# A change to a kernel

A Trainium2 kernel in raw Bass. Each change is traced through the code before it is run; then its result is given, and at the end why.

## The inputs

From the reference program:

~~~python
kernel_name = 'mk_sandwich_d1_jaxref_r4_cadaa4'
_drawn_inputs = setup_inputs
def setup_inputs(seed: int=0):
    np.random.seed(seed)
    _w = jnp.asarray
    def _L0_attn_setup():
        import math
        import jax, jax.numpy as jnp
        import numpy as np
        D_MODEL = 512
        NUM_HEADS = 16
        D_HEAD = D_MODEL // NUM_HEADS
        THETA = 10000.0
        def _rope_tables(seq_len, d_head):
            idx = jnp.arange(0, d_head, 2, dtype=jnp.float32)
            inv_freq = THETA ** (-idx / d_head)
            angles = jnp.arange(seq_len, dtype=jnp.float32)[:, None] * inv_freq[None, :]
            return (jnp.cos(angles), jnp.sin(angles))
        def _apply_rope(x, cos, sin):
            B, H, S, d = x.shape
            xp = x.reshape(B, H, S, d // 2, 2)
            xe, xo = (xp[..., 0], xp[..., 1])
            rot = jnp.stack([xe * cos - xo * sin, xe * sin + xo * cos], axis=-1)
            return rot.reshape(B, H, S, d)
        key = jax.random.key(seed)
        k_x, k_q, k_k, k_v, k_o = jax.random.split(key, 5)
        std = math.sqrt(2.0 / (D_MODEL + D_MODEL))
        x = jax.random.normal(k_x, (4, 512, D_MODEL), dtype=jnp.float32)
        Wq = jax.random.normal(k_q, (D_MODEL, D_MODEL), dtype=jnp.float32) * std
        Wk = jax.random.normal(k_k, (D_MODEL, D_MODEL), dtype=jnp.float32) * std
        Wv = jax.random.normal(k_v, (D_MODEL, D_MODEL), dtype=jnp.float32) * std
        Wo = jax.random.normal(k_o, (D_MODEL, D_MODEL), dtype=jnp.float32) * std
        return {'x': x, 'Wq': Wq, 'Wk': Wk, 'Wv': Wv, 'Wo': Wo}
    _L0_attn_in = _L0_attn_setup()
    def _L0_ffn_setup():
        import jax, jax.numpy as jnp
        import numpy as np
        E = 64
        K = 8
        D = 512
        F = 128
        FS = 128
        key = jax.random.key(seed)
        ks = jax.random.split(key, 9)
        s = 0.02
        return {'x': jax.random.normal(ks[0], (2, 256, D), jnp.float32), 'router_w': jax.random.normal(ks[1], (E, D), jnp.float32) * s, 'Wg': jax.random.normal(ks[2], (E, F, D), jnp.float32) * s, 'Wu': jax.random.normal(ks[3], (E, F, D), jnp.float32) * s, 'Wd': jax.random.normal(ks[4], (E, D, F), jnp.float32) * s, 'Wsg': jax.random.normal(ks[5], (FS, D), jnp.float32) * s, 'Wsu': jax.random.normal(ks[6], (FS, D), jnp.float32) * s, 'Wsd': jax.random.normal(ks[7], (D, FS), jnp.float32) * s, 'Wse': jax.random.normal(ks[8], (1, D), jnp.float32) * s}
    _L0_ffn_in = _L0_ffn_setup()
    _d = {'L0_attn_x': _L0_attn_in['x'], 'L0_attn_Wq': _L0_attn_in['Wq'], 'L0_attn_Wk': _L0_attn_in['Wk'], 'L0_attn_Wv': _L0_attn_in['Wv'], 'L0_attn_Wo': _L0_attn_in['Wo'], 'L0_ffn_router_w': _L0_ffn_in['router_w'], 'L0_ffn_Wg': _L0_ffn_in['Wg'], 'L0_ffn_Wu': _L0_ffn_in['Wu'], 'L0_ffn_Wd': _L0_ffn_in['Wd'], 'L0_ffn_Wsg': _L0_ffn_in['Wsg'], 'L0_ffn_Wsu': _L0_ffn_in['Wsu'], 'L0_ffn_Wsd': _L0_ffn_in['Wsd'], 'L0_ffn_Wse': _L0_ffn_in['Wse']}
    _x0 = _d['L0_attn_x']
    _d['L0_attn_x'] = jax.random.normal(jax.random.fold_in(jax.random.key(seed), 1), (4, 512, 512), dtype=_x0.dtype)
    del _x0
    return _d
def setup_inputs(seed=0):
    import zlib
    import numpy as np
    out = dict(_drawn_inputs(seed))
    spreads = {}
    factors = {}
    for name, (base, spread) in spreads.items():
        noise = np.random.default_rng([zlib.crc32(name.encode()), seed]).standard_normal(out[name].shape)
        drawn = base * np.exp(spread * noise) if base else spread * noise
        out[name] = jnp.asarray(drawn.astype(out[name].dtype))
    for name, factor in factors.items():
        out[name] = (out[name] * factor).astype(out[name].dtype)
    return out
~~~

## The kernel

This version passes the check below. Parts that the changes do not touch are left out, as marked.

~~~python
from contextlib import ExitStack
import numpy as np
import concourse.bass as bass
from concourse import mybir
FP32 = mybir.dt.float32
FP16 = mybir.dt.float16
INT32 = mybir.dt.int32
ACT = mybir.ActivationFunctionType
ALU = mybir.AluOpType
AX = mybir.AxisListType
P = 128
B, S, D = 4, 512, 512
H, DH = 16, 32
E, K, F = 64, 8, 128
THETA = 10000.0
EPS = 1e-5
TB = S // P
TILES = B * TB
DC = D // P
# ... lines 20 to 23 left out
GU = UNITS // G
GATEUP = 2 * F
MASKED = -1.0e38
SCALE = float(DH) ** -0.5
WCOLS = DC * GATEUP + D
NW = 8
# ... lines 30 to 36 stand in the diff
FIRST_STEPS = [("xt", 0), ("xt", 1), ("proj", 0), ("xt", 2), ("proj", 1), ("xt", 3), ("proj", 2), ("qkt", 0),
               ("proj", 3), ("qkt", 1), ("qkt", 2), ("qkt", 3)]
LAST_ON_DVE = (TILES - 3, TILES - 1)
LAST_ON_POOL = tuple(i for i in range(TILES) if i not in LAST_ON_DVE)
NORM_X_AT = (2 * GU + 13, 2 * GU + 15, 3 * GU + 1, 3 * GU + 3)
def misc_steps(g, s, last):
# ... lines 43 to 46 left out
def sandwich_kernel(nc, x, wqkv, wo, router, experts, rope, mask, headmask, ident, before, ones, upto, below,
                    steps, count, token, out):
    ctx = ExitStack()
    with ctx:
        def sb(name, shape, dtype=FP32):
            return ctx.enter_context(nc.sbuf_tensor(name, shape, dtype))
        def sem(name):
            return ctx.enter_context(nc.semaphore(name))
        x_sb = sb("x_sb", [P, TILES, D])
        attn_t = sb("attn_t", [P, TILES, G, P])
        x2_t = sb("x2_t", [P, DC, B * S])
        wo_sb = sb("wo_sb", [P, G, D])
        router_sb = sb("router_sb", [P, DC, E + 1])
        rope_sb = sb("rope_sb", [P, TB, 2 * DH])
        mask_sb = sb("mask_sb", [P, S])
# ... lines 62 to 67 left out
        steps_sb = sb("steps_sb", [E, TB * B])
        count_sb = sb("count_sb", [P, HIGH])
        count_h = sb("count_h", [P, HIGH], FP16)
        token_sb = sb("token_sb", [P, TILES])
        logits = sb("logits", [P, TILES, E + 1])
        stats = sb("stats", [P, TILES, 6])
        moments = sb("moments", [P, TILES, 2])
        rstd = sb("rstd", [P, TILES])
        small = sb("small", [P, 4, 8])
        top = sb("top", [P, TILES, K])
        rt = sb("rt", [P, 5, TILES])
        slot_i = sb("slot_i", [P, TILES, K], INT32)
        part_i = sb("part_i", [P, 2, TILES, K], INT32)
        low_1 = sb("low_1", [P, RING, P], FP16)
        high_1 = sb("high_1", [P, RING, HIGH], FP16)
        n_col = sb("n_col", [E, 4])
        n_cmp = sb("n_cmp", [E, TILES])
# ... lines 85 to 91 stand in the diff
        big = sb("big", [P, NW * WCOLS])
        wqkv_sb = big[:, 0:DC * G * QKV].rearrange("p (c g n) -> p c g n", c=DC, g=G)
        x_t = big[:, 6144:8192].rearrange("p (c n) -> p c n", c=DC)
        q_pad = big[:, 8192:12288].rearrange("p (a h n) -> p a h n", a=2, h=HG)
        w_ring = big[:, :].rearrange("p (r n) -> p r n", r=NW)
        work = sb("work", [P, 5120])
# ... lines 98 to 113 left out
        table_f = qkv_all[:, 2112:2112 + HIGH]
        table_z = qkv_all[:, 2112 + HIGH:2112 + 2 * HIGH]
        slot_f = work[:, 0:P].rearrange("p (t k) -> p t k", k=K)
        part_f = work[:, P:3 * P].rearrange("p (a t k) -> p a t k", a=2, k=K)
        n_rep = qkv_all[0:E, 2496:2496 + P]
        past_end = qkv_all[0:E, 2624:2624 + HIGH]
        prob_e = wo_sb[:, 0:2, :].rearrange("p a n -> p (a n)").rearrange("p (t e) -> p t e", e=E)
        prob_r = wo_sb[:, 2:4, :].rearrange("p a n -> p (a n)").rearrange("p (t e) -> p t e", e=E)
        slots = prob_r
        probs_t = x2_t[:, 0:2, :].rearrange("p c n -> p (c n)").rearrange("p (a k n) -> p a k n", a=8, k=TB)
        zeros = x2_t[:, 2:4, :]
# ... lines 125 to 137 stand in the diff
        av_bank = ps[:, 6, :]
        turn_bank = ps[:, 3, :]
        qkv_bank = ps[:, 7, :]
        NIN = 15
        s_in = [sem(f"s_in{i}") for i in range(NIN)]
        s_xin = [sem(f"s_xin{i}") for i in range(B)]
# ... lines 144 to 165 left out
        s_own = sem("s_own")
# ... lines 167 to 187 left out
        s_tables = sem("s_tables")
# ... lines 189 to 198 left out
        s_sy = sem("s_sy")
# ... lines 200 to 213 left out
        s_sum = sem("s_sum")
# ... lines 215 to 217 left out
        s_norm = sem("s_norm")
        s_fin = sem("s_fin")
        s_fin_dve = sem("s_fin_dve")
        s_out = sem("s_out")
        s_x2d = [sem(f"s_x2d{p}") for p in range(2)]
        s_combd = sem("s_combd")
# ... lines 224 to 230 stand in the diff
        out_v = out.rearrange("(t p) d -> p t d", p=P)
        sums_v = [r.rearrange("(t p) d -> p t d", p=P) for r in sum_rows]
        x2_v = x2_rows.rearrange("(t p) d -> p t d", p=P)
        LOADS = [(ident_sb[:, :], ident), (rope_sb[:, :, :], rope), (hmask_sb[:, :], headmask),
                 (mask_sb[:, :], mask), (wo_sb[:, :, :], wo), (router_sb[:, :, :], router),
                 (before_sb[:, :], before), (ones_sb[:, :], ones), (upto_sb[:, :], upto), (below_sb[:, :], below),
# ... lines 237 to 239 left out
        def every_batch(eng, body):
            with eng.Fori(0, B - 1) as b:
                body(b, False)
            body(B - 1, True)
# ... lines 244 to 248 left out
        def _(sp):
            sp.dma_start(x_sb[:, 0:TB, :], x_v[:, 0:TB, :]).then_inc(s_xin[0], 16)
            sp.dma_start(ident_sb[:, :], ident).then_inc(s_in[I_IDENT], 16)
            sp.dma_start(wqkv_sb[:, :, 0, :], wqkv[:, :, 0, :]).then_inc(s_in[I_WQKV0], 16)
            for i in (I_ROPE, I_HMASK, I_MASK):
                sp.dma_start(*LOADS[i]).then_inc(s_in[i], 16)
            sp.dma_start(wqkv_sb[:, :, 1:G, :], wqkv[:, :, 1:G, :]).then_inc(s_in[I_WQKV], 16)
            for b in range(1, B):
                sp.dma_start(x_sb[:, b * TB:(b + 1) * TB, :], x_v[:, b * TB:(b + 1) * TB, :]).then_inc(s_xin[b], 16)
            for i in range(I_WO, len(LOADS)):
                sp.dma_start(*LOADS[i]).then_inc(s_in[i], 16)
            sp.wait_ge(s_attn, B * G * TB)
            for r in range(NW - 1):
                sp.dma_start(w_ring[:, r, :], experts[r]).then_inc(s_wl[r], 16)
            sp.dma_start(w_ring[:, NW - 1, :], experts[E]).then_inc(s_ws, 16)
            for i in range(TILES):
                sp.wait_ge(s_x2, i + 1)
                sp.dma_start(x2_v[:, i, 0:D], xn[:, i % 2, :]).then_inc(s_x2d[i % 2], 16)
            sp.wait_ge(s_comb, 1)
            with nc.allow_non_contiguous_dma(reason="64 weights beside each row"):
                sp.dma_start(x2_v[:, :, D:XROW], prob_e).then_inc(s_combd, 16)
            sp.wait_ge(s_sdn, TILES)
            sp.dma_start(w_ring[:, NW - 1, :], experts[NW - 1]).then_inc(s_wl[NW - 1], 16)
            for r in range(NW):
                sp.wait_ge(s_wl[r], 16)
                sp.sem_inc(s_ready, 1)
            sp.wait_ge(s_tables, 4)
            with sp.Fori(0, E // NW - 1) as j:
                for r in range(NW):
                    end = sp.value_load(ends_i[0:1, bass.ts(j * NW + r, 1)], min_val=1, max_val=HIGH)
                    sp.wait_ge(s_dn, end)
                    sp.dma_start(w_ring[:, r, :], experts[j * NW + (r + NW)]).then_inc(s_wl[r], 16)
                    if r >= 2:
                        sp.wait_ge(s_wl[r - 2], (j + 2) * 16)
                        sp.sem_inc(s_ready, 1)
                for r in range(NW - 2, NW):
                    sp.wait_ge(s_wl[r], (j + 2) * 16)
# ... lines 286 to 295 stand in the diff
                else:
                    sp.wait_ge(s_fin_dve, LAST_ON_DVE.index(i) + 1)
                sp.dma_start(out_v[:, i, :], x_sb[:, i, :]).then_inc(s_out, 16)
            sp.wait_ge(s_out, 16 * TILES)
        @block.gpsimd
        def _(pool):
            def rope_group_tile(i4, g, t):
# ... lines 303 to 311 left out
                pool.tensor_tensor(out=rope_cos[:, :].rearrange("p (h d) -> p h d", h=2 * HG), in0=heads,
                                   in1=cos, op=ALU.mult).then_inc(s_rtmp, 1)
                pool.tensor_tensor(out=sin_pair[:, :, :, 0], in0=pair[:, :, :, 1], in1=nsin,
                                   op=ALU.mult).then_inc(s_rtmp, 1)
                pool.tensor_tensor(out=sin_pair[:, :, :, 1], in0=pair[:, :, :, 0], in1=psin,
                                   op=ALU.mult).then_inc(s_rtmp, 1)
                pool.wait_ge(s_rtmp, (n + 1) * 3)
                pool.tensor_tensor(out=roped[:, t % 2, :], in0=rope_cos[:, :], in1=rope_sin[:, :],
                                   op=ALU.add).then_inc(s_rope, 1)
                pool.wait_ge(s_rope, n + 1)
            pool.memset(zeros, 0.0).then_inc(s_zero, 1)
            pool.wait_ge(s_in[I_ROPE], 16)
            for t in range(TB):
                if t >= 2:
                    pool.wait_ge(s_qkt_ps, t - 1)
                rope_group_tile(0, 0, t)
# ... lines 328 to 334 stand in the diff
            def batch(b, last):
                for g in range(1, G + (not last)):
                    for t in range(TB):
                        rope_group_tile(b * G, g, t)
            every_batch(pool, batch)
            for i in range(TILES):
                pool.wait_ge(s_stat, i + 1)
                pool.tensor_tensor(out=x_sb[:, i, :], in0=x_sb[:, i, :], in1=delta[:, i % 2, :],
                                   op=ALU.add).then_inc(s_x1, 1)
            for i in range(TILES):
                pool.wait_ge(s_up, i + 1)
                if i >= 2:
# ... lines 347 to 358 stand in the diff
            last_row = pool.to_reg(B * S - 1)
            for p in range(2):
                pool.wait_ge(s_x2d[p], 16 * (TILES // 2))
            pool.wait_ge(s_combd, 16)
# ... lines 363 to 369 stand in the diff
                    pool.wait_ge(s_xg_ps, t - DEEP + 1)
                    pool.wait_ge(s_weight, t - DEEP + 1)
                gather(t % DEEP)
            with pool.Fori(0, quads) as j:
                for c in range(DEEP):
                    t = j * DEEP + (c + 1)
                    pool.wait_ge(s_idx, t + (DEEP + 1))
                    pool.wait_ge(s_xg_ps, t + 1)
                    pool.wait_ge(s_weight, t + 1)
# ... lines 379 to 385 stand in the diff
            pool.wait_ge(s_scatter[0], (quads * 2 + 2) * 16)
            pool.sem_inc(s_issue, 1)
            scatter(0)
            for q in range(DEEP):
                pool.wait_ge(s_gather[q], (quads + (2 if q == 0 else 1)) * 16)
                pool.sem_inc(s_issue, 1)
            pool.wait_ge(s_xg_ps, quads * DEEP + 3)
# ... lines 393 to 405 stand in the diff
            def root(first, last, k):
                act.wait_ge(s_ln, k)
                act.activation(rstd[:, first * TB:last * TB], moments[:, first * TB:last * TB, 1],
                               ACT.Sqrt).then_inc(s_std, 1)
            root(0, 1, 1)
# ... lines 411 to 423 left out
            root(1, B, 3)
            def exp(b, u):
                act.wait_ge(s_masked, b * UNITS + (u + 1))
                n = (u % GU // HG + 1) * P
                act.activation(probs[:, u % 4, 0:n], s_bank[u % 3][:, 0:n], ACT.Exp, bias=neg_max[:, u % 4:u % 4 + 1],
# ... lines 429 to 456 left out
            for i in range(TILES + 5):
                if i < TILES:
                    act.wait_ge(s_var, attention_roots(i))
                    act.activation(small[:, i % 4, 2:3], small[:, i % 4, 1:2], ACT.Sqrt).then_inc(s_sq, 1)
                if 2 <= i < TILES + 2:
                    k = i - 2
# ... lines 463 to 469 stand in the diff
                    act.wait_ge(s_x2t_ps, k + 1)
                    act.activation(x2_t[:, :, bass.ts(k, P)], ps[:, 2 + k % 2, :].rearrange("p (c n) -> p c n", c=DC),
                                   ACT.Copy).then_inc(s_x2t, 1)
                if i >= 5:
                    k = i - 5
                    act.wait_ge(s_log_ps, k + 1)
                    act.activation(logits[:, k, :], ps[:, 4 + k % 2, 0:E + 1], ACT.Copy).then_inc(s_log, 1)
            act.wait_ge(s_neg, 1)
            for i in range(TILES):
                act.activation(prob_e[:, i, :], logits[:, i, 0:E], ACT.Exp, bias=rt[:, 0, i:i + 1],
                               accum_out=rt[:, 1, i:i + 1]).then_inc(s_e1, 1)
            act.activation(rt[:, 4, :], logits[:, :, E], ACT.Exp, scale=-1.0).then_inc(s_e1, 1)
            for i in range(TILES + 1):
                if i < TILES:
# ... lines 484 to 486 left out
                    act.activation(gate[:, i % 2, :], ps[:, 2 + i % 2, 0:F], ACT.Silu).then_inc(s_silu, 1)
                    act.activation(up_s[:, i % 2, :], ps[:, 2 + i % 2, F:GATEUP], ACT.Copy).then_inc(s_up, 1)
                if i >= 1:
                    k = i - 1
                    act.wait_ge(s_sht, k + 1)
                    act.activation(hidden_t[:, k % 2, :], ps[:, 4, 0:P], ACT.Copy).then_inc(s_shte, 1)
                    act.wait_ge(s_sdn, k + 1)
                    if k == 0:
# ... lines 495 to 501 stand in the diff
                act.wait_ge(s_xg_ps, t + 1)
                act.activation(rows_t[:, p, :, :], ps[:, p, :].rearrange("p (c n) -> p c n", c=DC),
                               ACT.Copy).then_inc(s_xg, 1)
            def silu(t, p):
                act.wait_ge(s_gu, t + 1)
                act.activation(gate[:, p, :], ps[:, 2 + p, 0:F], ACT.Silu).then_inc(s_gate, 1)
# ... lines 508 to 511 left out
            with act.Fori(0, quads) as j:
                for c in range(DEEP):
                    t = j * DEEP + (c + 1)
                    silu(t, (c + 1) % 2)
                    turned(t + 2, (c + 1) % 2)
            act.preload_act_table(ACT.Sqrt)
            for b in range(B):
                act.wait_ge(s_lnb, b + 1)
# ... lines 520 to 526 stand in the diff
            def xt(b4, t):
                pe.wait_ge(s_xn, b4 + t + 1)
                if t == 0 and not isinstance(b4, int):
                    pe.wait_ge(s_qkt, b4 * G)
                elif t > 0:
                    pe.wait_ge(s_xt, b4 + t)
# ... lines 533 to 610 left out
            pe.wait_ge(s_attn, B * G * TB)
            pe.wait_ge(s_in[I_WO], 16)
            pe.wait_ge(s_in[I_ROUTER], 16)
            def project(i):
                if i >= 2:
                    pe.wait_ge(s_stat, i - 1)
                for g in range(G):
                    mm = pe.matmul(ps[:, i % 2, :], attn_t[:, i, g, :], wo_sb[:, g, :], start=(g == 0), stop=(g == G - 1))
                mm.then_inc(s_y_ps, 1)
            def turn_x2(i):
# ... lines 621 to 623 left out
                for c in range(DC):
                    mm = pe.transpose(ps[:, 2 + i % 2, bass.ts(c, P)], xn[:, i % 2, bass.ts(c, P)], ident_sb[:, :])
                mm.then_inc(s_x2t_ps, 1)
            def route(i):
# ... lines 628 to 630 left out
                for c in range(DC):
                    mm = pe.matmul(ps[:, 4 + i % 2, 0:E + 1], x2_t[:, c, bass.ts(i, P)], router_sb[:, c, :],
# ... lines 633 to 641 left out
            def shared_up(i):
# ... lines 643 to 647 left out
                for c in range(DC):
                    mm = pe.matmul(ps[:, 2 + i % 2, 0:GATEUP], x2_t[:, c, bass.ts(i, P)],
                                   w_ring[:, NW - 1, c * GATEUP:(c + 1) * GATEUP], start=(c == 0), stop=(c == DC - 1))
                mm.then_inc(s_sgu, 1)
            def shared_turn(i):
# ... lines 653 to 657 left out
                pe.transpose(ps[:, 4, 0:P], hidden[:, i % 2, :], ident_sb[:, :]).then_inc(s_sht, 1)
            def shared_down(i):
                pe.wait_ge(s_shte, i + 1)
                if i >= 1:
                    pe.wait_ge(s_sy, i)
                pe.matmul(ps[:, 5, :], hidden_t[:, i % 2, :], w_ring[:, NW - 1, DC * GATEUP:WCOLS],
                          start=True, stop=True).then_inc(s_sdn, 1)
            tables = ps[:, 7, :]
# ... lines 666 to 669 left out
            def place_rows():
# ... lines 671 to 675 left out
                for half in range(2):
                    o = ps[:, half, :]
                    mine = chosen[:, 8 * half:8 * half + 8, :].rearrange("p t e -> p (t e)")
                    ahead = earlier[:, 8 * half:8 * half + 8, :].rearrange("p t e -> p (t e)")
# ... lines 680 to 684 left out
            def tile_rows():
                pe.wait_ge(s_cnt, 2)
                pe.matmul(tables[0:1, 96:96 + HIGH], ones_sb[0:E, 0:1], past_end, start=True, stop=True).then_inc(s_row_ps, 1)
            def fill_table(n):
                for m in range(n * K, (n + 1) * K):
                    pe.wait_ge(s_high, m + 1)
                    mm = pe.matmul(ps[:, 6, 0:HIGH], low_1[:, m % RING, :], high_1[:, m % RING, :],
                                   start=(m == 0), stop=(m == TILES * K - 1))
# ... lines 693 to 709 left out
                fill_table(n)
            def turn_rows(t, q, r):
                p = q % 2
                pe.wait_ge(s_gather[q], r)
                if not isinstance(t, int) or t >= 2:
                    pe.wait_ge(s_xg, t - 1)
# ... lines 716 to 722 stand in the diff
                return pe.snap(slots_at[k], min_val=0, max_val=NW - 1)
            def up(t, p, slot):
                pe.wait_ge(s_xg, t + 1)
                for c in range(DC):
                    mm = pe.matmul(ps[:, 2 + p, 0:GATEUP], rows_t[:, p, c, :], w_ring[:, slot, c * GATEUP:(c + 1) * GATEUP],
                                   start=(c == 0), stop=(c == DC - 1))
                mm.then_inc(s_gu, 1)
            def turn_hidden(t, p):
                pe.wait_ge(s_hid, t + 1)
                pe.transpose(ps[:, 4, 0:P], hidden[:, p, :], ident_sb[:, :]).then_inc(s_ht_ps, 1)
            def down(t, p, slot):
                pe.wait_ge(s_ht, t + 1)
                pe.matmul(ps[:, 5 + p, :], hidden_t[:, p, :], w_ring[:, slot, DC * GATEUP:WCOLS],
# ... lines 736 to 742 stand in the diff
            up(0, 0, slot_of(0))
            turn_rows(2, 2, 16)
            turn_hidden(0, 0)
            up(1, 1, slot_of(1))
            with pe.Fori(0, quads) as j:
                for c in range(DEEP):
# ... lines 749 to 754 left out
            down(quads * DEEP, 0, slot_of(0))
        @block.vector
        def _(dve):
            def moments_of_input(first, last):
                done, n, k = 2 * first * TB, (last - first) * TB, 2 * min(first, 1)
                for b in range(first, last):
                    dve.wait_ge(s_xin[b], 16)
                    for t in range(b * TB, (b + 1) * TB):
                        dve.bn_stats(stats[:, t, :], x_sb[:, t, :]).then_inc(s_moments, 1)
                dve.wait_ge(s_moments, done + n)
                for t in range(first * TB, last * TB):
                    dve.bn_aggr(moments[:, t, :], stats[:, t, :]).then_inc(s_moments, 1)
                dve.wait_ge(s_moments, done + 2 * n)
                variances = moments[:, first * TB:last * TB, 1]
                dve.tensor_scalar(variances, variances, EPS, None, ALU.add).then_inc(s_ln, 1)
# ... lines 770 to 774 left out
            def norm_x(b4, t):
# ... lines 776 to 778 left out
                dve.tensor_scalar(xn[:, t % 2, :], x_sb[:, m, :], moments[:, m, 0:1], rstd[:, bass.ts(m, 1)],
                                  ALU.subtract, ALU.mult).then_inc(s_xn, 1)
            def take_qkt(i4, g, t):
# ... lines 782 to 786 left out
                dve.tensor_tensor(out=q_pad[:, g % 2, :, bass.ts(t, P)], in0=q, in1=hm, op=ALU.mult).then_inc(s_qkt, 1)
# ... lines 788 to 792 left out
            moments_of_input(1, B)
            dve.wait_ge(s_in[I_MASK], 16)
            def masked(b, u):
# ... lines 796 to 799 left out
                dve.tensor_tensor_reduce(sc, sc, mask_sb[:, S - n:S], -SCALE, 3.0e38, ALU.add, ALU.min,
                                         neg_max[:, u % 4:u % 4 + 1]).then_inc(s_masked, 1)
            def normed(b, u):
# ... lines 803 to 806 left out
                dve.tensor_scalar(probs[:, k, 0:n], probs[:, k, 0:n], rden[:, k:k + 1], None, ALU.mult).then_inc(s_probs, 1)
# ... lines 808 to 825 left out
            dve.tensor_copy(count_h[:, :], count_sb[:, :]).then_inc(s_own, 1)
            own = [1]
            def step(ins):
                own[0] += 1
                ins.then_inc(s_own, 1)
                dve.wait_ge(s_own, own[0])
            def mark(ins):
                own[0] += 1
                ins.then_inc(s_own, 1)
                return own[0]
            for i in range(TILES + 3):
                a, b, r, c = i, i - 1, i - 2, i - 3
                if a < TILES:
                    dve.wait_ge(s_y_ps, a + 1)
                    stats_done = mark(dve.bn_stats(stats[:, a, :], ps[:, a % 2, :]))
# ... lines 841 to 844 left out
                if a < TILES:
                    small_a = small[:, a % 4, :]
                    dve.wait_ge(s_own, stats_done)
                    moments_done = mark(dve.bn_aggr(small_a[:, 0:2], stats[:, a, :]))
                if 0 <= b < TILES:
                    dve.wait_ge(s_own, inverse_b)
                    dve.tensor_scalar(delta[:, b % 2, :], ps[:, b % 2, :], small_b[:, 0:1], small_b[:, 3:4],
                                      ALU.subtract, ALU.mult).then_inc(s_stat, 1)
                if a < TILES:
                    dve.wait_ge(s_own, moments_done)
                    dve.tensor_scalar(small_a[:, 1:2], small_a[:, 1:2], EPS, None, ALU.add).then_inc(s_var, 1)
# ... lines 856 to 859 left out
                if 0 <= r < TILES:
                    dve.wait_ge(s_x1, r + 1)
                    stats_done = mark(dve.bn_stats(stats[:, r, :], x_sb[:, r, :]))
                if 0 <= c < TILES:
                    dve.wait_ge(s_own, inverse_c)
# ... lines 865 to 867 left out
                    dve.tensor_scalar(xn[:, c % 2, :], x_sb[:, c, :], small_c[:, 4:5], small_c[:, 7:8],
                                      ALU.subtract, ALU.mult).then_inc(s_x2, 1)
                if 0 <= r < TILES:
                    small_r = small[:, r % 4, :]
                    dve.wait_ge(s_own, stats_done)
                    step(dve.bn_aggr(small_r[:, 4:6], stats[:, r, :]))
                    dve.tensor_scalar(small_r[:, 5:6], small_r[:, 5:6], EPS, None, ALU.add).then_inc(s_var, 1)
            dve.wait_ge(s_log, TILES)
            step(dve.tensor_reduce(rt[:, 0, :], logits[:, :, 0:E], AX.X, ALU.max))
            dve.tensor_scalar(rt[:, 0, :], rt[:, 0, :], -1.0, None, ALU.mult).then_inc(s_neg, 1)
            dve.memset(earlier[:, 0, :], 0.0).then_inc(s_own, 1)
            own[0] += 1
            dve.wait_ge(s_e1, TILES + 1)
            step(dve.reciprocal(rt[:, 2, :], rt[:, 1, :]))
            step(dve.tensor_scalar(rt[:, 4, :], rt[:, 4, :], 1.0, None, ALU.add))
            dve.reciprocal(rt[:, 4, :], rt[:, 4, :]).then_inc(s_sigmoid, 1)
            def per_tile(a):
                return a.rearrange("p (t o) -> p t o", o=1).broadcast_to([P, TILES, E])
            step(dve.tensor_tensor(out=prob_e, in0=prob_e, in1=per_tile(rt[:, 2, :]), op=ALU.mult))
            for i in range(TILES):
                dve.max(top[:, i, :], prob_e[:, i, :]).then_inc(s_own, 1)
            own[0] += TILES
            dve.wait_ge(s_own, own[0])
            for i in range(TILES):
                dve.match_replace(prob_r[:, i, :], top[:, i, :], prob_e[:, i, :], -1.0).then_inc(s_own, 1)
            own[0] += TILES
            dve.wait_ge(s_own, own[0])
            step(dve.tensor_scalar(chosen, prob_r, -1.0, None, ALU.is_equal))
            for i in range(TILES):
                ins = dve.tensor_tensor(out=earlier[:, i + 1, :], in0=earlier[:, i, :], in1=chosen[:, i, :], op=ALU.add)
                if i < TILES - 1:
                    step(ins)
            ins.then_inc(s_route, 1)
            step(dve.tensor_reduce(rt[:, 3, :], top[:, :, :], AX.X, ALU.add))
            step(dve.reciprocal(rt[:, 3, :], rt[:, 3, :]))
            step(dve.tensor_tensor(out=prob_e, in0=prob_e, in1=chosen, op=ALU.mult))
            dve.tensor_tensor(out=prob_e, in0=prob_e, in1=per_tile(rt[:, 3, :]), op=ALU.mult).then_inc(s_comb, 1)
# ... lines 905 to 908 left out
            step(dve.tensor_copy(n_col[:, 0:1], ps[0:E, 7, 0:1]))
            step(dve.tensor_scalar(n_cmp[:, :], steps_sb[:, :], n_col[:, 0:1], None, ALU.is_lt))
            step(dve.tensor_reduce(n_col[:, 1:2], n_cmp[:, :], AX.X, ALU.add))
            step(dve.tensor_scalar(n_col[:, 1:2], n_col[:, 1:2], 1.0, None, ALU.max))
            dve.tensor_scalar(n_rep, ones_sb[0:E, :], n_col[:, 1:2], None, ALU.mult).then_inc(s_cnt, 1)
            dve.wait_ge(s_ends_ps, 1)
# ... lines 915 to 923 stand in the diff
                                         in0=ps[:, half, :].rearrange("p (t e) -> p t e", e=E), scalar=1.0,
                                         in1=chosen[:, 8 * half:8 * half + 8, :], op0=ALU.add,
                                         op1=ALU.mult).then_inc(s_own, 1)
            own[0] += 2
            dve.wait_ge(s_own, own[0])
            for i in range(TILES):
                dve.max(slot_f[:, i, :], slots[:, i, :]).then_inc(s_own, 1)
            own[0] += TILES
            dve.wait_ge(s_own, own[0])
            step(dve.tensor_scalar(slot_i[:, :, :], slot_f[:, :, :], -1.0, None, ALU.add))
            dve.tensor_scalar(part_i[:, 0], slot_i[:, :, :], P - 1, None, ALU.bitwise_and).then_inc(s_own, 1)
            dve.tensor_scalar(part_i[:, 1], slot_i[:, :, :], 7, None, ALU.logical_shift_right).then_inc(s_own, 1)
            own[0] += 2
            dve.wait_ge(s_own, own[0])
            step(dve.tensor_copy(part_f[:, :, :, :], part_i[:, :, :, :]))
            dve.wait_ge(s_row_ps, 1)
            tile_expert = ps[0:1, 7, 96:96 + HIGH]
            dve.memset(col_i[:, HIGH:COLS], E - 1).then_inc(s_own, 1)
            dve.memset(weights_i[:, HIGH:COLS], E).then_inc(s_own, 1)
# ... lines 943 to 954 stand in the diff
                    dve.wait_ge(s_one_used, m - RING + 1)
                dve.tensor_scalar(low_1[:, m % RING, :], count_h[:, 0:P], part_f[:, 0, t, k:k + 1], None, ALU.is_equal)
                dve.tensor_scalar(high_1[:, m % RING, :], count_h[:, :], part_f[:, 1, t, k:k + 1], token_sb[:, t:t + 1],
                                  ALU.is_equal, ALU.mult).then_inc(s_high, 1)
            dve.wait_ge(s_one_used, TILES * K)
            step(dve.tensor_copy(table_f, ps[:, 6, 0:HIGH]))
            step(dve.tensor_scalar(table_z, table_f, 0.0, float(B * S + 1), ALU.is_equal, ALU.mult))
            step(dve.scalar_tensor_tensor(out=token_i[:, 0:HIGH], in0=table_f, scalar=-1.0, in1=table_z,
                                          op0=ALU.add, op1=ALU.add))
            dve.memset(token_i[:, HIGH:COLS], B * S).then_inc(s_table, 1)
# ... lines 965 to 971 stand in the diff
                return dve.value_load(col_i[0:1, bass.ts(t, 1)], min_val=0, max_val=E - 1)
            def weight(t, q, r):
                col = expert_of(t)
                dve.wait_ge(s_gather[q], r)
                dve.tensor_scalar(wcol[:, q % 2:q % 2 + 1], rows[:, q, D:XROW][:, bass.ts(col, 1)], 1.0, None,
                                  ALU.mult).then_inc(s_weight, 1)
            def hide(t, p):
                dve.wait_ge(s_gate, t + 1)
                dve.wait_ge(s_weight, t + 1)
                dve.scalar_tensor_tensor(out=hidden[:, p, :], in0=gate[:, p, :], scalar=wcol[:, p:p + 1],
# ... lines 982 to 988 stand in the diff
                dve.wait_ge(s_ht_ps, t + 1)
                dve.tensor_scalar(hidden_t[:, p, :], ps[:, 4, 0:P], 1.0, None, ALU.mult).then_inc(s_ht, 1)
            for t in range(DEEP):
                stage_gather(t, t)
            weight(0, 0, 16)
            stage_gather(DEEP, 0)
            hide(0, 0)
# ... lines 996 to 1032 stand in the diff
                    dve.bn_aggr(moments[:, i, :], stats[:, i, :]).then_inc(s_own, 1)
                own[0] += TB
                dve.wait_ge(s_own, own[0])
                variances = moments[:, bass.ts(b, TB), 1]
                dve.tensor_scalar(variances, variances, EPS, None, ALU.add).then_inc(s_lnb, 1)
# ... lines 1038 to 1044 stand in the diff
    inv_freq = (np.float32(THETA) ** (-idx / np.float32(DH))).astype(np.float32)
    angles = np.arange(S, dtype=np.float32)[:, None] * inv_freq[None, :]
    cos, sin = np.cos(angles).astype(np.float32), np.sin(angles).astype(np.float32)
    rope = np.concatenate([np.repeat(cos, 2, axis=1), -sin, sin], axis=1)
    rope = np.ascontiguousarray(rope.reshape(TB, P, 2 * DH).transpose(1, 0, 2))
    mask = np.zeros((P, S), np.float32)
    mask[:, S - P:] = np.where(np.arange(P)[None, :] > np.arange(P)[:, None], MASKED, 0.0)
# ... lines 1052 to 1054 left out
    tables = {
# ... lines 1056 to 1061 left out
        "count": np.broadcast_to(np.arange(HIGH), (P, HIGH)),
# ... lines 1063 to 1065 left out
def kernel(L0_attn_x, L0_attn_Wq, L0_attn_Wk, L0_attn_Wv, L0_attn_Wo, L0_ffn_router_w, L0_ffn_Wg, L0_ffn_Wu,
# ... lines 1067 to 1078 left out
    arrays = {
        "x": np.asarray(L0_attn_x).reshape(B * S, D),
# ... lines 1081 to 1088 left out
    args = [nc.dram_tensor(n, a.shape, mybir.dt.from_np(a.dtype), kind="ExternalInput").ap() for n, a in arrays.items()]
    out = nc.dram_tensor("out", (B * S, D), FP32, kind="ExternalOutput").ap()
    sandwich_kernel(nc, *args, out)
    r = run_bass_kernel_spmd(nc, [arrays], core_ids=[0])
    return r.results[0]["out"].reshape(B, S, D)
~~~

## The check

Each version is built for the chip and then run in the instruction-level simulator with its race detector on. The run must end, and the outputs must be finite and agree with the reference within bounds. A version can fail by a data race, a semaphore race, a deadlock, NaN or inf, wrong values, a read of memory that it has not written, or a refusal by the build. The simulator fills memory that was never written with NaN and refuses most reads of bytes that still belong to an earlier tile.

## Change 1, to the kernel above

~~~diff
--- before.py
+++ after.py
@@ -30,7 +30,8 @@
 XROW = D + E
 HIGH = (B * S * K + E * (P - 1)) // P + 1
 RING = 8
-DEEP = 4
+DEEP = 6
+TABLES = 3
 COLS = HIGH + 2 * DEEP
 STEPS = {"proj": (1, 3, 6, 10), "qkt": (4, 6, 9, 13)}
 LAST_STEPS = {"xt": (0, 2, 4, 6), "proj": (2, 5, 8, 11), "qkt": (7, 9, 12, 15)}
@@ -85,7 +86,7 @@
         ends_i = sb("ends_i", [1, E], INT32)
         pairs_i = sb("pairs_i", [1, 2], INT32)
         weights_i = sb("weights_i", [1, COLS], INT32)
-        ring_i = sb("ring_i", [1, COLS // DEEP, 2 * DEEP], INT32)
+        ring_i = sb("ring_i", [1, COLS // DEEP, DEEP + 2], INT32)
         col_i = sb("col_i", [1, COLS], INT32)
         token_i = sb("token_i", [P, COLS], INT32)
         idx = sb("idx", [P, DEEP, 2], INT32)
@@ -125,13 +126,17 @@
         x2_flat = x2_t[:, :, :].rearrange("p c n -> p (c n)")
         rows = x2_flat[:, 0:DEEP * XROW].rearrange("p (a n) -> p a n", a=DEEP)
         y_sb = x2_flat[:, DEEP * XROW:DEEP * (XROW + D)].rearrange("p (a n) -> p a n", a=DEEP)
-        sums = x2_t[:, :, :].rearrange("p c n -> p (c n)").rearrange("p (a s t n) -> p a s t n", a=2, s=2, t=TB)
         y_shared = attn_t[:, :, :, :].rearrange("p t g n -> p t (g n)")
+        batch_sums = TABLES * TB * D
+        sums = [a.rearrange("p (s t n) -> p s t n", s=TABLES, t=TB) for a in (
+            big[:, 0:batch_sums], big[:, batch_sums:2 * batch_sums],
+            x2_t[:, :, :].rearrange("p c n -> p (c n)")[:, 0:batch_sums],
+            y_shared.rearrange("p t n -> p (t n)")[:, 0:batch_sums])]
         neg_max = sb("neg_max", [P, 4])
         den = sb("den", [P, 4])
         rden = sb("rden", [P, 4])
         x2_rows = nc.dram_tensor("x2_rows", (B * S, XROW), FP32).ap()
-        sum_rows = [nc.dram_tensor(f"sum_rows{p}", (B * S, D), FP32).ap() for p in range(2)]
+        sum_rows = [nc.dram_tensor(f"sum_rows{p}", (B * S, D), FP32).ap() for p in range(TABLES)]
         ps = ctx.enter_context(nc.psum_tensor("ps", [P, 8, 512], FP32))
         s_bank = [ps[:, i, :] for i in range(3)]
         pt_bank = [ps[:, 4 + i, :] for i in range(2)]
@@ -224,7 +229,7 @@
         s_wl = [sem(f"s_wl{r}") for r in range(NW)]
         s_ws = sem("s_ws")
         s_gather = [sem(f"s_gather{q}") for q in range(DEEP)]
-        s_scatter = [sem(f"s_scatter{p}") for p in range(2)]
+        s_scatter = [sem(f"s_scatter{p}") for p in range(TABLES)]
         s_sums = [sem(f"s_sums{p}") for p in range(4)]
         block = ctx.enter_context(nc.Block())
         x_v = x.rearrange("(t p) d -> p t d", p=P)
@@ -286,10 +291,8 @@
                     sp.sem_inc(s_ready, 1)
             sp.wait_ge(s_routed, 1)
             for b in range(B):
-                if b >= 2:
-                    sp.wait_ge(s_sum, (b - 1) * TB)
-                for p in range(2):
-                    sp.dma_start(sums[:, b % 2, p, :, :], sums_v[p][:, b * TB:(b + 1) * TB, :]).then_inc(s_sums[b], 16)
+                for p in range(TABLES):
+                    sp.dma_start(sums[b][:, p, :, :], sums_v[p][:, b * TB:(b + 1) * TB, :]).then_inc(s_sums[b], 16)
             for i in range(TILES):
                 if i in LAST_ON_POOL:
                     sp.wait_ge(s_fin, LAST_ON_POOL.index(i) + 1)
@@ -328,7 +331,7 @@
             pool.wait_ge(s_zero, 1)
             for b in range(1, B):
                 pool.wait_ge(s_xin[b], 16)
-            for p in range(2):
+            for p in range(1, TABLES):
                 for half in range(2):
                     pool.dma_start(sums_v[p][:, 8 * half:8 * half + 8, :],
                                    zeros.rearrange("p c n -> p (c n)").rearrange("p (t n) -> p t n", n=D)).then_inc(s_scatter[p], 16)
@@ -347,12 +350,16 @@
                     pool.wait_ge(s_sht, i - 1)
                 pool.tensor_tensor(out=hidden[:, i % 2, :], in0=gate[:, i % 2, :], in1=up_s[:, i % 2, :],
                                    op=ALU.mult).then_inc(s_shid, 1)
+            for half in range(2):
+                pool.wait_ge(s_sy, 8 * half + 8)
+                pool.dma_start(sums_v[0][:, 8 * half:8 * half + 8, :],
+                               y_shared[:, 8 * half:8 * half + 8, :]).then_inc(s_scatter[0], 16)
             def gather(q):
                 pool.indirect_dma_start(rows[:, q, :], None, x2_rows,
                                         bass.IndirectOffsetOnAxis(ap=idx[:, q, 0:1], axis=0), bounds_check=last_row,
                                         oob_is_err=False).then_inc(s_gather[q], 16)
             def scatter(q):
-                p = q % 2
+                p = q % TABLES
                 pool.indirect_dma_start(sum_rows[p], bass.IndirectOffsetOnAxis(ap=idx[:, q, 1:2], axis=0), y_sb[:, q, :],
                                         None, bounds_check=last_row, oob_is_err=False,
                                         compute_op=ALU.add).then_inc(s_scatter[p], 16)
@@ -363,7 +370,7 @@
             pool.wait_ge(s_sht, TILES)
             pool.wait_ge(s_shte, TILES)
             pool.wait_ge(s_tables, 4)
-            quads = pool.value_load(pairs_i[0:1, 1:2], min_val=(HIGH - TILES * 4) // DEEP, max_val=HIGH // DEEP)
+            quads = pool.value_load(pairs_i[0:1, 1:2], min_val=(B * S * K // P + DEEP - 2) // DEEP, max_val=(HIGH + DEEP - 2) // DEEP)
             for t in range(DEEP + 1):
                 pool.wait_ge(s_idx, t + 1)
                 if t >= DEEP:
@@ -379,7 +386,7 @@
                     pool.sem_inc(s_issue, 1)
                     gather((c + 1) % DEEP)
                     pool.wait_ge(s_y, t)
-                    pool.wait_ge(s_scatter[c % 2], (j * 2 + (c // 2 + 2)) * 16)
+                    pool.wait_ge(s_scatter[c % TABLES], (j * 2 + (c // TABLES + 2)) * 16)
                     pool.sem_inc(s_issue, 1)
                     scatter(c)
             pool.wait_ge(s_y, quads * DEEP + 1)
@@ -393,13 +400,13 @@
             pool.sem_inc(s_issue, 1)
             pool.wait_ge(s_weight, quads * DEEP + 2)
             pool.sem_inc(s_issue, 1)
-            for p in range(2):
-                pool.wait_ge(s_scatter[p], (quads * 2 + (3 - p)) * 16)
+            for p in range(TABLES):
+                pool.wait_ge(s_scatter[p], (quads * 2 + (3 if p == 0 else 2)) * 16)
                 pool.sem_inc(s_issue, 1)
             pool.sem_inc(s_routed, 1)
             for i in LAST_ON_POOL:
                 pool.wait_ge(s_norm, i + 1)
-                pool.tensor_tensor(out=x_sb[:, i, :], in0=x_sb[:, i, :], in1=y_shared[:, i, :],
+                pool.tensor_tensor(out=x_sb[:, i, :], in0=x_sb[:, i, :], in1=sums[i // TB][:, 0, i % TB, :],
                                    op=ALU.add).then_inc(s_fin, 1)
         @block.scalar
         def _(act):
@@ -463,7 +470,7 @@
                     act.wait_ge(s_var, residual_roots(k))
                     act.activation(small[:, k % 4, 6:7], small[:, k % 4, 5:6], ACT.Sqrt).then_inc(s_sq, 1)
                 if i == 4:
-                    for p in range(2):
+                    for p in range(1, TABLES):
                         act.wait_ge(s_scatter[p], 32)
                 if 4 <= i < TILES + 4:
                     k = i - 4
@@ -495,7 +502,7 @@
                         act.wait_ge(s_sigmoid, 1)
                     act.activation(y_shared[:, k, :], ps[:, 5, :], ACT.Copy, scale=rt[:, 4, k:k + 1]).then_inc(s_sy, 1)
             act.wait_ge(s_tables, 4)
-            quads = act.value_load(pairs_i[0:1, 1:2], min_val=(HIGH - TILES * 4) // DEEP, max_val=HIGH // DEEP)
+            quads = act.value_load(pairs_i[0:1, 1:2], min_val=(B * S * K // P + DEEP - 2) // DEEP, max_val=(HIGH + DEEP - 2) // DEEP)
             def turned(t, p):
                 need = act.value_load(weights_i[0:1, bass.ts(t, 1)], min_val=1, max_val=E)
                 act.wait_ge(s_ready, need)
@@ -520,7 +527,8 @@
                 act.activation(rstd[:, bass.ts(b, TB)], moments[:, bass.ts(b, TB), 1], ACT.Sqrt).then_inc(s_lnf, 1)
                 act.wait_ge(s_lnd, b + 1)
                 for i in range(b * TB, (b + 1) * TB):
-                    act.activation(y_shared[:, i, :], y_shared[:, i, :], ACT.Identity, bias=moments[:, i, 0:1],
+                    y = sums[b][:, 0, i - b * TB, :]
+                    act.activation(y, y, ACT.Identity, bias=moments[:, i, 0:1],
                                    scale=rstd[:, i:i + 1]).then_inc(s_norm, 1)
         @block.tensor
         def _(pe):
@@ -716,7 +724,7 @@
                 for c in range(DC):
                     mm = pe.transpose(ps[:, p, bass.ts(c, P)], rows[:, q, bass.ts(c, P)], ident_sb[:, :])
                 mm.then_inc(s_xg_ps, 1)
-            slots_at = [pe.alloc_register(f"weights_slot{k}") for k in range(2 * DEEP)]
+            slots_at = [pe.alloc_register(f"weights_slot{k}") for k in range(DEEP + 2)]
             def load_slots(j):
                 pe.load(slots_at, ring_i[0:1, bass.ts(j, 1), :].rearrange("o j k -> o (j k)"))
             def slot_of(k):
@@ -736,7 +744,7 @@
                           start=True, stop=True).then_inc(s_dn, 1)
             pe.wait_ge(s_table, 1)
             pe.sem_inc(s_dn, 1)
-            quads = pe.value_load(pairs_i[0:1, 1:2], min_val=(HIGH - TILES * 4) // DEEP, max_val=HIGH // DEEP)
+            quads = pe.value_load(pairs_i[0:1, 1:2], min_val=(B * S * K // P + DEEP - 2) // DEEP, max_val=(HIGH + DEEP - 2) // DEEP)
             turn_rows(0, 0, 16)
             load_slots(0)
             turn_rows(1, 1, 16)
@@ -915,9 +923,11 @@
             dve.tensor_copy(n_col[:, 2:3], ps[0:E, 7, 8:9]).then_inc(s_own, 1)
             dve.tensor_scalar(ends_i[:, :], ps[0:1, 7, 16:16 + E], 1.0, None, ALU.add).then_inc(s_tables, 1)
             own[0] += 1
-            step(dve.tensor_scalar(pairs_i[:, 0:1], ps[0:1, 7, 15 + E:16 + E], float(DEEP // 2), None, ALU.add))
+            bodies = rt[0:1, 3, 0:1]
+            step(dve.tensor_scalar(bodies, ps[0:1, 7, 15 + E:16 + E], (DEEP - 3) / 2, 1.0 / DEEP, ALU.add, ALU.mult))
+            step(dve.tensor_scalar(bodies, bodies, 8388608.0, None, ALU.add))
             dve.tensor_scalar(past_end, count_sb[0:E, :], n_col[:, 2:3], None, ALU.is_ge).then_inc(s_cnt, 1)
-            dve.tensor_scalar(pairs_i[:, 1:2], pairs_i[:, 0:1], 2, None, ALU.logical_shift_right).then_inc(s_tables, 1)
+            dve.tensor_scalar(pairs_i[:, 1:2], bodies, -8388608.0, None, ALU.add).then_inc(s_tables, 1)
             dve.wait_ge(s_slots_ps, 1)
             for half in range(2):
                 dve.scalar_tensor_tensor(out=slots[:, 8 * half:8 * half + 8, :],
@@ -943,12 +953,12 @@
             own[0] += 2
             step(dve.tensor_scalar(col_i[:, 0:HIGH], tile_expert, float(E - 1), None, ALU.min))
             dve.tensor_scalar(weights_i[:, 0:HIGH], tile_expert, float(E - 1), 1.0, ALU.min, ALU.add).then_inc(s_tables, 1)
-            by_four = col_i[:, :].rearrange("o (j k) -> o j k", k=DEEP)
-            step(dve.tensor_scalar(ring_i[:, :, 0:DEEP], by_four, NW - 1, None, ALU.bitwise_and))
-            dve.tensor_scalar(ring_i[:, 0:COLS // DEEP - 1, DEEP:2 * DEEP], by_four[:, 1:, :], NW - 1, None,
+            by_body = col_i[:, :].rearrange("o (j k) -> o j k", k=DEEP)
+            step(dve.tensor_scalar(ring_i[:, :, 0:DEEP], by_body, NW - 1, None, ALU.bitwise_and))
+            dve.tensor_scalar(ring_i[:, 0:COLS // DEEP - 1, DEEP:DEEP + 2], by_body[:, 1:, 0:2], NW - 1, None,
                               ALU.bitwise_and).then_inc(s_own, 1)
             own[0] += 1
-            dve.memset(ring_i[:, COLS // DEEP - 1, DEEP:2 * DEEP], 0).then_inc(s_tables, 1)
+            dve.memset(ring_i[:, COLS // DEEP - 1, DEEP:DEEP + 2], 0).then_inc(s_tables, 1)
             for m in range(TILES * K):
                 t, k = divmod(m, K)
                 if m >= RING:
@@ -965,7 +975,7 @@
             dve.wait_ge(s_table, 1)
             dve.wait_ge(s_tables, 4)
             wcol = small[:, 0, 0:2]
-            quads = dve.value_load(pairs_i[0:1, 1:2], min_val=(HIGH - TILES * 4) // DEEP, max_val=HIGH // DEEP)
+            quads = dve.value_load(pairs_i[0:1, 1:2], min_val=(B * S * K // P + DEEP - 2) // DEEP, max_val=(HIGH + DEEP - 2) // DEEP)
             def stage_gather(t, q):
                 dve.tensor_scalar(idx[:, q, 0:1], token_i[:, bass.ts(t, 1)], 0, None, ALU.add).then_inc(s_idx, 1)
             def expert_of(t):
@@ -982,7 +992,7 @@
                                          in1=ps[:, 2 + p, F:GATEUP], op0=ALU.mult, op1=ALU.mult).then_inc(s_hid, 1)
             def take_y(t, q, r):
                 dve.wait_ge(s_dn, t + 2)
-                dve.wait_ge(s_scatter[q % 2], r)
+                dve.wait_ge(s_scatter[q % TABLES], r)
                 dve.tensor_scalar(idx[:, q, 1:2], token_i[:, bass.ts(t, 1)], 0, None, ALU.add)
                 dve.tensor_scalar(y_sb[:, q, :], ps[:, 5 + q % 2, :], 1.0, None, ALU.mult).then_inc(s_y, 1)
             def take_hidden(t, p):
@@ -996,37 +1006,38 @@
             take_hidden(0, 0)
             weight(1, 1, 16)
             stage_gather(DEEP + 1, 1)
+            for p in range(TABLES):
+                dve.wait_ge(s_scatter[p], 32)
             with dve.Fori(0, quads) as j:
                 for c in range(DEEP):
                     t = j * DEEP + (c + 1)
                     hide(t, (c + 1) % 2)
-                    take_y(t - 1, c, (j * 2 + (c // 2 + 1)) * 16)
+                    take_y(t - 1, c, (j * 2 + (c // TABLES + 1)) * 16)
                     take_hidden(t, (c + 1) % 2)
                     q = (c + 2) % DEEP
                     weight(t + 1, q, (j + (1 + (c + 2) // DEEP)) * 16)
                     stage_gather(t + (DEEP + 1), q)
             take_y(quads * DEEP, 0, (quads * 2 + 1) * 16)
             def gather_sum(i):
-                y = y_shared[:, i, :]
                 b, t = divmod(i, TB)
-                step(dve.tensor_tensor(out=y, in0=y, in1=sums[:, b % 2, 0, t, :], op=ALU.add))
-                dve.tensor_tensor(out=y, in0=y, in1=sums[:, b % 2, 1, t, :], op=ALU.add).then_inc(s_sum, 1)
+                y = sums[b][:, 0, t, :]
+                step(dve.tensor_tensor(out=y, in0=y, in1=sums[b][:, 1, t, :], op=ALU.add))
+                dve.tensor_tensor(out=y, in0=y, in1=sums[b][:, 2, t, :], op=ALU.add).then_inc(s_sum, 1)
             def last_scales(b):
                 dve.wait_ge(s_lnf, b + 1)
                 roots, means = rstd[:, bass.ts(b, TB)], moments[:, bass.ts(b, TB), 0]
                 step(dve.reciprocal(roots, roots))
                 dve.scalar_tensor_tensor(out=means, in0=means, scalar=-1.0, in1=roots, op0=ALU.mult,
                                          op1=ALU.mult).then_inc(s_lnd, 1)
-            dve.wait_ge(s_sy, TILES)
             for b in range(B):
-                dve.wait_ge(s_sums[b], 32)
+                dve.wait_ge(s_sums[b], 16 * TABLES)
                 for t in range(TB):
                     gather_sum(b * TB + t)
                     if t == 0 and b >= 1:
                         last_scales(b - 1)
                 dve.wait_ge(s_sum, (b + 1) * TB)
                 for i in range(b * TB, (b + 1) * TB):
-                    dve.bn_stats(stats[:, i, :], y_shared[:, i, :]).then_inc(s_own, 1)
+                    dve.bn_stats(stats[:, i, :], sums[b][:, 0, i - b * TB, :]).then_inc(s_own, 1)
                 own[0] += TB
                 dve.wait_ge(s_own, own[0])
                 for i in range(b * TB, (b + 1) * TB):
@@ -1038,7 +1049,7 @@
             last_scales(B - 1)
             for i in LAST_ON_DVE:
                 dve.wait_ge(s_norm, i + 1)
-                dve.tensor_tensor(out=x_sb[:, i, :], in0=x_sb[:, i, :], in1=y_shared[:, i, :],
+                dve.tensor_tensor(out=x_sb[:, i, :], in0=x_sb[:, i, :], in1=sums[i // TB][:, 0, i % TB, :],
                                   op=ALU.add).then_inc(s_fin_dve, 1)
 def _constants():
     idx = np.arange(0, DH, 2, dtype=np.float32)
~~~

### Trace

1. Hunks in order.
- Constants: DEEP 4→6, TABLES=3. HIGH = 24512//128+1 = 192 and COLS = 204.
- `ring_i` becomes [1,34,8].
- `sums` becomes four views (big twice, x2_t, y_shared). `sum_rows`, `sums_v` and `s_scatter` become three; `s_gather` grows to six.
- SP: three loads per batch, no `s_sum` wait.
- Pool: zero fill for tables 1 and 2, table 0 seeded from `y_shared`, scatter table q%3, new `quads` bounds, new loop and final waits, and the last add reads `sums`.
- ACT: waits on tables 1 and 2; in-place Identity on `sums[b]`.
- PE: eight slot registers, new bounds.
- DVE: `bodies` arithmetic in rt[0:1,3,0:1], ring table, `take_y` counts, waits for 32 before the loop, three-table sum, and `wait_ge(s_sy, TILES)` removed.

2. Shapes. 204/6 = 34, so `by_body` is [1,34,6]; `by_body[:,1:,0:2]` is [1,33,2] and matches `ring_i[:,0:33,6:8]`. The memset fills row 33. `rows` takes x2_flat 0:3456 and `y_sb` 3456:6528, inside DC·B·S = 8192. WCOLS = 1536, so `big` holds 12288 floats, exactly 2·6144. 6144 also fits in x2_t and in attn_t (8192 each). SBUF growth: token_i, weights_i, col_i and idx add 16 bytes each, while ring_i falls from 400 to 272 words, so the net is smaller. No space fault.

3. Trip count. Tiles 0..6·quads must cover T tiles, so quads = ceil((T-1)/6). The code forms (T+1.5)/6, adds 2^23 and writes fp32. T=128: 21.583 rounds to 22, and ceil(127/6)=22. T=133: 22.417 rounds to 22, and 132/6=22. T=134: 22.583 rounds to 23, correct. Fractions stay at least 1/12 from a half, so the inexact 1/6 does no harm. Would both additions in one instruction skip the rounding? The sum is stored in fp32 `bodies` by a `step`, and the subtraction is a later instruction. Bounds: (128+4)//6 = 22 and (192+4)//6 = 32, and T is at least 128 with 16384 rows placed. Closed.

4. Does `bodies` destroy a live rt value? rt[:,3,:] is last read by the `prob_e` multiply carrying `s_comb`. After it come several `step` calls on the same strictly FIFO engine before the new write. Each dependent read waits on `s_own`, and the final subtraction follows the second step. `s_tables` still gets ends, pairs, weights_i and ring memset, which is 4. Closed.

5. Gather ring. The Pool prelude issues tiles 0..6; `s_idx` gets 6+2 = 8 from the DVE prelude. First trip t=1: wait `s_idx` 8, `s_xg_ps` 2, `s_weight` 2, then gather tile 7 into slot 1. Tile 1 used that slot and has been turned and weighed. DVE then takes weight of tile 2, slot 2, at 16, and stages tile 8 into idx slot 2 after gather 2 landed. At c=4, tile 6 is in slot 0 and waits (0+1+1)·16 = 32, its second gather. Middle, j=10,c=5: t=66, weight of tile 67, slot 1, waits (10+1+1)·16=192, the twelfth gather of slot 1 (tiles 1,7,..,67). Last at quads=32: t=192 stages tile 199, below 204. Final waits: slot 0 at (quads+2)·16, the rest (quads+1)·16, matching seven prelude gathers.

6. Scatter ring. Tile 6j+c uses table c%3, so each table gets two scatters a body, after two fills. Pool waits (2j + c//3 + 2)·16: at j=0, c=0,1,2 give 32 and c=3 gives 48, the scatter of tile 0 landed. At j=10,c=4: 23·16, and table 1 has had 2+20+1. Accumulating DMAs on one table are therefore serial, as the Trainium skill on DMA demands for accumulates touching the same bytes. The last: table 0 waits (2q+2)·16, then scatter(0), final 2q+3; tables 1 and 2 end at 2q+2. Exact.

7. `take_y` must not overwrite slot c before tile 6(j-1)+c is scattered. That scatter brings its table to 2j+c//3+1, and the wait is that times 16. The in-between scatter (three tiles earlier) is issued only after the former completed, so increments of two DMAs cannot mix. Could a first-trip wait of 16 be met by halves of the two fills? The DVE waits 32 on all three tables first. The epilogue `(quads*2+1)*16` matches too.

8. Fills. Zero DMAs read x2_t 4096:8192; ACT waits 32 on tables 1 and 2 before writing x2_t, and table 0 no longer reads zeros. The seed halves wait `s_sy` 8 and 16, and ACT bumps `s_sy` on each `y_shared` copy in order. Does the seed close a cycle? ACT needs `s_shid`, whose Pool loop stands before the seed, and `s_sigmoid`, produced by DVE before anything waits on gathers. No cycle. Table 0 then counts 32, and tile 0's scatter waits for it.

9. Stale rows. Padding indices are B*S and are skipped. The enlarged `rows` lies wholly in x2_t, which ACT filled for all tiles, so skipped rows hold finite data and are not scattered. Tiles past T use expert 63 and need `s_ready` 64, and 8+56 increments exist.

10. Final loads overwrite big, x2_t and y_shared at once after `s_routed`.
- big: SP itself has waited every `s_wl`; the last `down` precedes `s_y` 6·quads+1, which Pool waits, and the `up` reads come earlier on PE, where matmuls complete in order.
- x2_t: Pool waits all gathers, `s_xg_ps` 6·quads+3, `s_weight` 6·quads+2 and all scatters, covering `rows` and `y_sb`.
- y_shared: the seed DMAs are inside table 0's final count.
The four views are disjoint, so the removed `s_sum` wait guarded nothing that remains. `s_sums[b]` reaches 48, which DVE waits.

11. Tail. DVE adds tables 1 and 2 into table 0, with a `step` between; bn_stats follows `s_sum`. ACT's in-place Identity follows `s_lnd`, itself behind `s_lnf` and `s_lnb`. Final adds wait `s_norm` and read the same view. The shared term enters once, through the seed. Removing the `s_sy` wait leaves no direct reader of that output on DVE.

12. PE slots: `slots_at` has eight registers. The loop lines that call `slot_of`, and the gather counts for PE inside it, are left out; the printed prelude uses slots 0 and 1. Parity p = q%2 survives since 6 is even. If the loop looks ahead as ACT's `turned(t + 2, ...)` does, c+2 reaches 7, which fits.

13. Weighing: no fault on printed lines. The riskiest access is the batch load over `w_ring` and `rows`, closed by `pool.sem_inc(s_routed, 1)` behind the gather, turn, weight and scatter waits. What stays open is only the unseen PE loop body. The forecast is a pass.

Verdict before the run: it passes the check (chance of passing: 85 in 100).

### Result

The version passed the check. It also gave the right result on a Trainium2 chip.

## Why change 1 passed

A near version failed with a semaphore race:

~~~text
SemaphoreRace: DVE (I-8329) waits for semaphore $215 s_scatter0 >= 16, which can be met by SP (I-115) (incremented it to 16) and also by SP (I-117) (incremented it to 32): on hardware the wait may pass after either.
~~~

From that version to this one:

~~~diff
--- before.py
+++ after.py
@@ -273,8 +273,4 @@
             with nc.allow_non_contiguous_dma(reason="64 weights beside each row"):
                 sp.dma_start(x2_v[:, :, D:XROW], prob_e).then_inc(s_combd, 16)
-            for half in range(2):
-                sp.wait_ge(s_sy, 8 * half + 8)
-                sp.dma_start(sums_v[0][:, 8 * half:8 * half + 8, :],
-                             y_shared[:, 8 * half:8 * half + 8, :]).then_inc(s_scatter[0], 16)
             sp.wait_ge(s_sdn, TILES)
             sp.dma_start(w_ring[:, NW - 1, :], experts[NW - 1]).then_inc(s_wl[NW - 1], 16)
@@ -355,4 +351,8 @@
                 pool.tensor_tensor(out=hidden[:, i % 2, :], in0=gate[:, i % 2, :], in1=up_s[:, i % 2, :],
                                    op=ALU.mult).then_inc(s_shid, 1)
+            for half in range(2):
+                pool.wait_ge(s_sy, 8 * half + 8)
+                pool.dma_start(sums_v[0][:, 8 * half:8 * half + 8, :],
+                               y_shared[:, 8 * half:8 * half + 8, :]).then_inc(s_scatter[0], 16)
             def gather(q):
                 pool.indirect_dma_start(rows[:, q, :], None, x2_rows,
@@ -1007,4 +1007,6 @@
             weight(1, 1, 16)
             stage_gather(DEEP + 1, 1)
+            for p in range(TABLES):
+                dve.wait_ge(s_scatter[p], 32)
             with dve.Fori(0, quads) as j:
                 for c in range(DEEP):
~~~

The easiest place to break was the first `take_y` in the DVE loop. At j=0, c=0 it runs `dve.wait_ge(s_scatter[q % TABLES], r)` with r = 16, while table 0 receives two seed DMAs of 16 each.

In the near version SP issued both, and nothing printed made DVE see 32 first. The message names DVE waiting for `s_scatter0 >= 16`, reachable by SP I-115 (to 16) or SP I-117 (to 32). The rule is the checker's, as its message states it. The Trainium skill on DMA agrees that two DMAs in flight on one semaphore can mix their increments.

Here the loop `dve.wait_ge(s_scatter[p], 32)` stands before the `Fori`, so both fills are complete when the wait for 16 is met. Later counts stay distinct, because Pool waits for the preceding total before each scatter into a table.

In the kernel before the change, both tables were zero-filled and ACT waited for 32 on each before it wrote `x2_t`, so DVE came behind that. The new table 0 seed has no such ACT wait.

Moving the seed from SP to Pool changes the issuer. Whether the move alone would clear the message was not run. In the near version the early wait guards only a first use of slot 0, so harm on a chip looks unlikely; not run.

The trace in hindsight. Step 7 decided it. It asked whether "a first-trip wait of 16" could be met by halves of the two fills, and closed it with the DVE wait for 32, the very line the near version lacked. The recount agrees: HIGH 192, COLS 204, 22 to 32 trips, 23·16 at j=10, c=4, and 48 on each `s_sums[b]`. Step 12 rested on left-out PE loop lines and an assumed look-ahead of two; the pass settles that doubt for the simulator's run, and the correct chip result for that run.

To carry over. When a counted semaphore gains two initial DMAs, check that every engine whose later wait is below their sum has first waited for the full sum, or is ordered behind one that has, or knows in another way that both have landed, or that the increment the wait does not count is ordered after that wait or after the increments it counts.
